# A change to a kernel

A Trainium2 kernel in Tile for eight cores. Each change is traced through the code before it is run; then its result is given, and at the end why.

## The inputs

From the reference program:

~~~python
kernel_name = 'mk_macaron_d2_jaxref_r8_38b5b1'
~~~

The reference program's inputs, by name, type and shape, before any split over the cores:

~~~text
L0_attn_x: bfloat16 [8, 256, 128]
L0_attn_w_q: bfloat16 [128, 128]
L0_attn_w_k: bfloat16 [128, 128]
L0_attn_w_v: bfloat16 [128, 128]
L0_attn_w_o: bfloat16 [128, 128]
L0_ffn_W_in: bfloat16 [128, 128]
L0_ffn_in_norm_w: bfloat16 [128]
L0_ffn_Wr: bfloat16 [8, 128]
L0_ffn_expert_bias: bfloat16 [8]
L0_ffn_Wg: bfloat16 [8, 512, 128]
L0_ffn_Wu: bfloat16 [8, 512, 128]
L0_ffn_Wd: bfloat16 [8, 128, 512]
L0_ffn_enorm_w: bfloat16 [8, 128]
L0_ffn_out_norm_w: bfloat16 [128]
L0_ffn_W_out: bfloat16 [128, 128]
L1_attn_W_uv: bfloat16 [128, 256]
L1_attn_W_o: bfloat16 [128, 128]
L1_attn_rpe_in_w: bfloat16 [1, 32]
L1_attn_rpe_hid_w: bfloat16 [3, 32, 32]
L1_attn_rpe_ln_g: bfloat16 [3, 32]
L1_attn_rpe_ln_b: bfloat16 [3, 32]
L1_attn_rpe_out_w: bfloat16 [32, 128]
L1_attn_decay_gamma: bfloat16 [128]
L1_ffn_W_r: bfloat16 [128, 128]
L1_ffn_W_k: bfloat16 [128, 128]
L1_ffn_W_v: bfloat16 [128, 128]
L1_ffn_mu_r: bfloat16 [128]
L1_ffn_mu_k: bfloat16 [128]
~~~

## The kernel

This version passes the check below.

~~~python
import numpy as np
import ml_dtypes
import concourse.bass as bass
from concourse import mybir
F32 = mybir.dt.float32
BF = mybir.dt.bfloat16
I32 = mybir.dt.int32
U32 = mybir.dt.uint32
ALU = mybir.AluOpType
ACT = mybir.ActivationFunctionType
AX = mybir.AxisListType
LN_EPS = 1e-5
RMS_EPS = float(np.finfo(np.float32).eps)
SCALE = 8 ** -0.5
V_SCALE, SUM_MIN, SUM_MAX = 2.0 ** -20, 1e-33, 1e31
def input_shard_spec():
    return {"L0_attn_x": (("core_a", "core_b", "hbm"), None, None)}
def _consts():
    n = np.arange(256)[:, None].astype(np.float64)
    f = np.arange(256)[None, :] + 0.5
    th = 2 * np.pi * n * f / 512
    C, S = np.cos(th), np.sin(th)
    fwd = np.concatenate([C, -S], axis=1)
    inv = np.concatenate([C, -S], axis=1).T / 256.0
    bf = ml_dtypes.bfloat16
    fwd = fwd.reshape(128, 1024)
    inv = inv.reshape(4, 128, 128, 2).transpose(1, 0, 3, 2).reshape(128, 1024)
    big = np.concatenate([fwd, inv], axis=1).astype(bf)
    p = np.arange(128)
    ncol = np.stack([2 * p, 2 * p + 1], axis=1)
    mask = np.stack([((p % 32) // 8 == j) for j in range(4)], axis=1)
    iota8 = np.tile(np.arange(8), (128, 1))
    f32c = np.concatenate([ncol, mask, iota8], axis=1).astype(np.float32)
    return big, f32c
def kernel(tc, ins, outs):
    nc = tc.nc
    out = outs[0]
    bigc, f32c = _consts()
    bigc_d = nc.inline_tensor(bigc, name="bigc")
    f32c_d = nc.inline_tensor(f32c, name="f32c")
    V, A, G, T, S = nc.vector, nc.scalar, nc.gpsimd, nc.tensor, nc.sync
    with tc.sbuf_pool(name="w", bufs=1) as wp, tc.sbuf_pool(name="sm", bufs=2) as sm, \
            tc.sbuf_pool(name="act", bufs=3) as ap_, tc.psum_pool(name="ps", bufs=4) as pp:
        def ps(shape, dt=F32, tag="g"):
            return pp.tile(shape, dt, name="ps_" + tag, tag=tag, bufs={"g": 2, "u": 3, "y": 2, "o": 1}[tag])
        x = wp.tile([128, 2, 128], F32, name="x")
        xb = wp.tile([128, 2, 128], BF, name="xb")
        S.dma_start(out=xb[:], in_=ins["L0_attn_x"][0].rearrange("(p c) d -> p c d", c=2))
        cf = wp.tile([128, f32c.shape[1]], F32, name="cf")
        cb = wp.tile([128, bigc.shape[1]], BF, name="cb")
        w_n = wp.tile([128, 9, 128], BF, name="w_n")
        wr_n = wp.tile([8, 128], BF, name="wr_n")
        rows = wp.tile([8, 128], BF, name="rows")
        ncol, mask, iota8 = cf[:, 0:2], cf[:, 2:6], cf[:, 6:14]
        Fwd = cb[:, 0:1024].rearrange("p (c f) -> p c f", c=2)
        Inv = cb[:, 1024:2048].rearrange("p (t n) -> p t n", t=4)
        A.dma_start(out=w_n[:, 0, :], in_=ins["L0_ffn_W_in"][:, :])
        A.dma_start(out=cf[:], in_=f32c_d[:, :])
        tc.keep_in_program_order(A.preload_act_table(ACT.Silu))
        idf_t = wp.tile([128, 128], F32, name="idf")
        idb_t = wp.tile([128, 128], BF, name="idb")
        idf, idb = idf_t[:], idb_t[:]
        G.memset(idf, 0.0)
        G.affine_select(out=idf, in_=idf, compare_op=ALU.not_equal, fill=1.0, base=0, pattern=[[-1, 128]],
                        channel_multiplier=1)
        V.tensor_copy(idb, idf)
        ebias = wp.tile([128, 8], BF, name="ebias")
        hidb = wp.tile([32, 3, 32], BF, name="hidb")
        outw = wp.tile([32, 128], BF, name="outw")
        lngb = wp.tile([128, 6, 32], BF, name="lngb")
        winb = wp.tile([128, 1, 32], BF, name="winb")
        gmr = wp.tile([1, 128], BF, name="gmr")
        for o_, i_ in ((rows[0:1, :], ins["L0_ffn_in_norm_w"][None, :]),
                       (wr_n[:], ins["L0_ffn_Wr"][:, :]),
                       (ebias[:], ins["L0_ffn_expert_bias"][:].partition_broadcast(128)),
                       (winb[:], ins["L1_attn_rpe_in_w"][:, :].partition_broadcast(128)),
                       (lngb[:, 0:3, :], ins["L1_attn_rpe_ln_g"][:, :].partition_broadcast(128)),
                       (lngb[:, 3:6, :], ins["L1_attn_rpe_ln_b"][:, :].partition_broadcast(128)),
                       (hidb[:], ins["L1_attn_rpe_hid_w"].rearrange("l f o -> f l o")),
                       (outw[:], ins["L1_attn_rpe_out_w"][:, :]),
                       (gmr[:], ins["L1_attn_decay_gamma"][None, :])):
            G.dma_start(out=o_, in_=i_)
        gT, uT, dT = [], [], []
        enw = wp.tile([128, 8, 128], BF, name="enw")
        for e in range(4):
            g_ = wp.tile([128, 8, 128], BF, name=f"wgT{e}")
            u_ = wp.tile([128, 8, 128], BF, name=f"wuT{e}")
            d_ = wp.tile([128, 4, 256], BF, name=f"wdT{e}")
            for t_, nme in ((g_, "L0_ffn_Wg"), (u_, "L0_ffn_Wu")):
                S.dma_start_transpose(t_[:].rearrange("p c f -> p (c f)"),
                                      ins[nme][2 * e:2 * e + 2].rearrange("e f d -> (e f) d"))
            S.dma_start_transpose(d_[:], ins["L0_ffn_Wd"][2 * e:2 * e + 2].rearrange("e d f -> (e d) f"))
            gT.append(g_); uT.append(u_); dT.append(d_)
            if e == 0:
                S.dma_start(out=enw[:], in_=ins["L0_ffn_enorm_w"][:, :].partition_broadcast(128))
        for i, nme in enumerate(["L0_ffn_out_norm_w", "L1_ffn_mu_r", "L1_ffn_mu_k"]):
            S.dma_start(out=rows[1 + i:2 + i, :], in_=ins[nme][None, :])
        S.dma_start(out=cb[:, 0:2048], in_=bigc_d[:, 0:2048])
        for i, nme in enumerate(["L0_ffn_W_out", "L0_attn_w_q", "L0_attn_w_k", "L0_attn_w_v", "L0_attn_w_o",
                                 "L1_ffn_W_r", "L1_ffn_W_k", "L1_ffn_W_v"]):
            S.dma_start(out=w_n[:, 1 + i, :], in_=ins[nme][:, :])
        wuv = wp.tile([128, 256], BF, name="wuv")
        S.dma_start(out=wuv[:], in_=ins["L1_attn_W_uv"][:, :])
        wo1 = wp.tile([128, 128], BF, name="wo1")
        S.dma_start(out=wo1[:], in_=ins["L1_attn_W_o"][:, :])
        mhalf = wp.tile([128, 64], F32, name="mhalf")
        G.memset(mhalf[:], -0.5)
        onesd = wp.tile([128, 2], BF, name="onesd")
        G.memset(onesd[:], 1.0 / 128)
        V.tensor_copy(x[:], xb[:])
        wst = sm.tile([128, 6], F32, name="wst")
        wmv = sm.tile([128, 2], F32, name="wmv")
        wic = sm.tile([128, 128], F32, name="wic")
        V.bn_stats(wst[:], w_n[:, 0, :])
        V.bn_aggr(wmv[:], wst[:])
        V.tensor_scalar(wic[:], w_n[:, 0, :], wmv[:, 0:1], None, ALU.subtract)
        wip = ps([128, 128], tag="g")
        T.transpose(wip[:], wic[:], idf)
        w_inT = wp.tile([128, 128], F32, name="w_inT")
        A.copy(w_inT[:], wip[:])
        pwr = ps([128, 16], BF, "g")
        T.transpose(pwr[:, 0:8], wr_n[:], idb[0:8, 0:8])
        wrT = wp.tile([128, 8], F32, name="wrT")
        A.copy(wrT[:], pwr[:, 0:8])
        T.transpose(pwr[:, 8:9], rows[0:1, :], idb[0:1, 0:1])
        cols = wp.tile([128, 4], F32, name="cols")
        gmc = wp.tile([128, 1], F32, name="gmc")
        T.transpose(pwr[:, 10:11], gmr[:], idb[0:1, 0:1])
        inwc = wp.tile([128, 1], F32, name="inwc")
        A.copy(inwc[:], pwr[:, 8:9])
        A.copy(gmc[:], pwr[:, 10:11])
        inw = inwc[:]
        onw, mur, muk = (cols[:, i:i + 1] for i in range(1, 4))
        onwh = wp.tile([128, 1], F32, name="onwh")
        mur1 = wp.tile([128, 2], F32, name="mur1")
        W = {}
        def tr4(g0, names, tag):
            tp = ps([128, 4, 128], BF, tag)
            wt = wp.tile([128, 4, 128], BF, name="wt%d" % g0)
            for i in range(4):
                T.transpose(tp[:, i, :], w_n[:, g0 + i, :], idb)
            V.tensor_copy(wt[:], tp[:])
            for i in range(4):
                W[names[i]] = wt[:, i, :]
        def scaled(src, sc, nme):
            o = wp.tile([128, 128], BF, name=nme)
            V.tensor_scalar_mul(o[:], src, sc)
            W[nme] = o[:]
        def weights_a():
            tr4(1, ("w_outT", "wqT", "wkT", "wvT"), "g")
            pc = ps([128, 8], BF, "g")
            T.transpose(pc[:, 0:4], rows[0:4, :], idb[0:4, 0:4])
            V.tensor_copy(cols[:], pc[:, 0:4])
            V.tensor_scalar_mul(onwh[:], onw, 0.5)
            scaled(W["w_outT"], onwh[:], "w_outS")
        def weights_b():
            tr4(5, ("woT", "wr", "wk", "wv"), "y")
            V.tensor_scalar(mur1[:], cols[:, 2:4], -1.0, 1.0, ALU.mult, ALU.add)
            scaled(W["wr"], mur, "wrA"), scaled(W["wr"], mur1[:, 0:1], "wrB")
            scaled(W["wk"], muk, "wkA"), scaled(W["wk"], mur1[:, 1:2], "wkB")
            scaled(W["wv"], 0.25, "wvR")
            cj = wp.tile([128, 128], BF, name="cj")
            V.tensor_scalar_add(cj[:], idb, -1.0 / 128)
            wp_ = ps([128, 128], tag="y")
            T.matmul(wp_[:], cj[:], wuv[:, 128:256], start=True, stop=True)
            wvc = wp.tile([128, 128], BF, name="wvc")
            V.tensor_copy(wvc[:], wp_[:])
            W["wvc"] = wvc[:]
        def rsqrt(o, i, eps):
            shp = list(o.shape)
            V.tensor_scalar_add(o, i, eps)
            n = int(np.prod(shp[1:]))
            e_ = mhalf[:, 0:n]
            if len(shp) == 3:
                e_ = e_.rearrange("p (a b) -> p a b", a=shp[1])
            return G.tensor_tensor(o, o, e_, ALU.pow)
        Tr2 = wp.tile([128, 4, 128], F32, name="Tr2")
        TiN = wp.tile([128, 4, 128], F32, name="TiN")
        def position_kernel():
            def silu2(o, src, shape):
                th = sm.tile(shape, F32, name="th_rpe%d" % shape[0])
                A.activation(th[:], src, ACT.Tanh, scale=0.5)
                V.scalar_tensor_tensor(o, th[:], 1.0, src, ALU.add, ALU.mult)
            def normed(h, i):
                st = sm.tile([128, 2, 6], F32, name="st_r")
                mv = sm.tile([128, 2, 2], F32, name="mv_r")
                rs = sm.tile([128, 2], F32, name="rs_r")
                hn = sm.tile([128, 2, 32], F32, name="hn_r")
                hb = sm.tile([128, 2, 32], BF, name="hb_r")
                for c in range(2):
                    V.bn_stats(st[:, c, :], h[:, c, :])
                for c in range(2):
                    V.bn_aggr(mv[:, c, :], st[:, c, :])
                rsqrt(rs[:], mv[:, :, 1], 4 * LN_EPS)
                for c in range(2):
                    V.tensor_scalar(hn[:, c, :], h[:, c, :], mv[:, c, 0:1], rs[:, c:c + 1], ALU.subtract, ALU.mult)
                V.tensor_mul(hn[:], hn[:], lngb[:, i:i + 1, :].to_broadcast([128, 2, 32]))
                V.tensor_add(hb[:], hn[:], lngb[:, 3 + i:4 + i, :].to_broadcast([128, 2, 32]))
                return hb
            gp = wp.tile([128, 256], F32, name="gp")
            g2 = wp.tile([128, 8], F32, name="g2")
            A.activation(g2[:, 0:1], gmc[:], ACT.Tanh, scale=0.5)
            V.tensor_scalar(g2[:, 0:1], g2[:, 0:1], 0.005, 0.995, ALU.mult, ALU.add)
            G.memset(gp[:, 0:1], 1.0)
            for k in range(8):
                w_ = 1 << k
                V.tensor_scalar_mul(gp[:, w_:2 * w_], gp[:, 0:w_], g2[:, k:k + 1])
                if k < 7:
                    V.tensor_mul(g2[:, k + 1:k + 2], g2[:, k:k + 1], g2[:, k:k + 1])
            h0 = sm.tile([128, 2, 32], F32, name="h0_rpe")
            for c in range(2):
                V.tensor_scalar_mul(h0[:, c, :], winb[:, 0, :], ncol[:, c:c + 1])
            h = sm.tile([128, 2, 32], F32, name="h_rpe")
            silu2(h[:], h0[:], [128, 2, 32])
            hb = normed(h, 0)
            yield
            for i in range(3):
                hp = ps([32, 2, 128], BF, "y")
                for c in range(2):
                    T.transpose(hp[:, c, :], hb[:, c, :], idb)
                hT = sm.tile([32, 2, 128], BF, name="hT_r")
                V.tensor_copy(hT[:], hp[:])
                yield
                if i < 2:
                    op = ps([128, 2, 32], tag="y")
                    for c in range(2):
                        T.matmul(op[:, c, :], hT[:, c, :], hidb[:, i, :], start=True, stop=True)
                    h = sm.tile([128, 2, 32], F32, name="h_rpe")
                    silu2(h[:], op[:], [128, 2, 32])
                    hb = normed(h, i + 1)
                else:
                    op = ps([32, 2, 128], tag="g")
                    T.matmul(op[:], hidb[:, i, :], hT[:], start=True, stop=True)
                    h = sm.tile([32, 2, 128], BF, name="h3_rpe")
                    silu2(h[:], op[:], [32, 2, 128])
                yield
            tp = ps([128, 256], tag="g")
            T.matmul(tp[:], outw[:], h[:], start=True, stop=True)
            td = sm.tile([128, 256], BF, name="td")
            V.scalar_tensor_tensor(td[:].rearrange("d (c p) -> d c p", c=2), tp[:].rearrange("d (c p) -> d c p", c=2),
                                   0.5, gp[:].rearrange("d (p c) -> d c p", c=2), ALU.mult, ALU.mult)
            yield
            tq = ps([128, 2, 128], BF, "g")
            for c in range(2):
                T.transpose(tq[:, c, :], td[:, 128 * c:128 * c + 128], idb)
            tdec = sm.tile([128, 2, 128], BF, name="tdec")
            V.tensor_copy(tdec[:], tq[:])
            yield
            tf = ps([128, 4, 128], tag="g")
            for t in range(4):
                for c in range(2):
                    T.matmul(tf[:, t, :], Fwd[:, c, 128 * t:128 * t + 128], tdec[:, c, :], start=c == 0, stop=c == 1)
            A.copy(Tr2[:, 0:2, :], tf[:, 0:2, :])
            A.mul(TiN[:, 0:2, :], tf[:, 2:4, :], -1.0)
            A.copy(TiN[:, 2:4, :], tf[:, 2:4, :])
            G.tensor_copy(Tr2[:, 2:4, :], Tr2[:, 0:2, :])
        def layernorm_T(x, dt, hold=False, ret_rstd=False):
            st = sm.tile([128, 2, 6], F32, name="st")
            mv = sm.tile([128, 2, 2], F32, name="mv")
            rstd = sm.tile([128, 2], F32, name="rstd")
            z = sm.tile([128, 2, 128], dt, name="z" + dt.name)
            for c in range(2):
                V.bn_stats(st[:, c, :], x[:, c, :])
                V.bn_aggr(mv[:, c, :], st[:, c, :])
            last = rsqrt(rstd[:], mv[:, :, 1], LN_EPS)
            if hold:
                tc.hold_ready_signals([list(range(8))], behind=last.ins)
            p_ = ps([128, 2, 128], dt, "y")
            for c in range(2):
                V.tensor_scalar(z[:, c, :], x[:, c, :], mv[:, c, 0:1], rstd[:, c:c + 1], ALU.subtract, ALU.mult)
                T.transpose(p_[:, c, :], z[:, c, :], idf if dt == F32 else idb)
            return (p_, rstd) if ret_rstd else p_
        def new_x():
            return sm.tile([128, 2, 128], F32, name="xr")
        def moe(x, xb_in=None, hook=None):
            st = sm.tile([128, 2, 6], F32, name="st")
            mv = sm.tile([128, 2, 2], F32, name="mv")
            ve = sm.tile([128, 2], F32, name="ve")
            if xb_in is None:
                xp = ps([128, 2, 128])
            else:
                xp = ps([128, 2, 128], BF)
            zT = sm.tile([128, 2, 128], F32, name="zTf")
            for c in range(2):
                T.transpose(xp[:, c, :], (x if xb_in is None else xb_in)[:, c, :], idf if xb_in is None else idb)
            A.copy(zT[:], xp[:])
            for c in range(2):
                V.bn_stats(st[:, c, :], x[:, c, :])
                V.bn_aggr(mv[:, c, :], st[:, c, :])
            V.tensor_scalar(ve[:], mv[:, :, 1], LN_EPS, RMS_EPS, ALU.add, ALU.mult)
            ri = sm.tile([128, 2], F32, name="ri")
            hs = sm.tile([128, 2, 128], F32, name="hs")
            sq = sm.tile([128, 2, 128], BF, name="sqh")
            hT = sm.tile([128, 256], BF, name="hT")
            hTf = sm.tile([128, 256], F32, name="hTf")
            hps = [ps([128, 128], tag="u") for _ in range(2)]
            for c in range(2):
                T.matmul(hps[c][:], zT[:, c, :], w_inT[:], start=True, stop=True)
                A.activation(sq[:, c, :], hps[c][:], ACT.Square, scale=128 ** -0.5, accum_out=ri[:, c:c + 1])
            G.tensor_add(ri[:], ri[:], ve[:])
            G.tensor_tensor(ri[:], ri[:], mhalf[:, 0:2], ALU.pow)
            hts = [ps([128, 128], tag="y") for _ in range(2)]
            for c in range(2):
                V.tensor_scalar_mul(hs[:, c, :], hps[c][:], ri[:, c:c + 1])
                T.transpose(hts[c][:], hs[:, c, :], idf)
            V.tensor_scalar_mul(hT[:, 0:128], hts[0][:], inw)
            A.mul(hT[:, 128:256], hts[1][:], inw)
            V.tensor_scalar_mul(hTf[:, 128:256], hts[1][:], inw)
            A.mul(hTf[:, 0:128], hts[0][:], inw)
            gt = sm.tile([128, 2, 8], F32, name="gt")
            def router():
                lp = ps([128, 2, 8])
                for c in range(2):
                    T.matmul(lp[:, c, :], hTf[:, 128 * c:128 * c + 128], wrT[:], start=True, stop=True)
                lg = sm.tile([128, 2, 8], F32, name="lg")
                lb = sm.tile([128, 2, 8], F32, name="lb")
                V.tensor_copy(lg[:], lp[:])
                G.tensor_add(lb[:], lg[:], ebias[:, None, :].to_broadcast([128, 2, 8]))
                m8 = sm.tile([128, 2, 8], F32, name="m8")
                ix = sm.tile([128, 2, 8], U32, name="ix")
                ixf = sm.tile([128, 2, 8], F32, name="ixf")
                for c in range(2):
                    V.max(m8[:, c, :], lb[:, c, :])
                    V.max_index(ix[:, c, :], m8[:, c, :], lb[:, c, :])
                G.tensor_copy(ixf[:], ix[:])
                o1 = sm.tile([128, 2, 8], F32, name="o1")
                o2 = sm.tile([128, 2, 8], F32, name="o2")
                D = sm.tile([128, 2, 8], F32, name="D")
                M = sm.tile([128, 2, 8], F32, name="M")
                io = iota8[:, None, :].to_broadcast([128, 2, 8])
                V.tensor_tensor(o1[:], io, ixf[:, :, 0:1].to_broadcast([128, 2, 8]), ALU.is_equal)
                V.tensor_tensor(o2[:], io, ixf[:, :, 1:2].to_broadcast([128, 2, 8]), ALU.is_equal)
                G.tensor_sub(D[:], o1[:], o2[:])
                G.tensor_add(M[:], o1[:], o2[:])
                dl = sm.tile([128, 2, 8], F32, name="dl")
                G.tensor_mul(dl[:], D[:], lg[:])
                ds = sm.tile([128, 2], F32, name="ds")
                V.reduce_sum(ds[:], dl[:], AX.X)
                A.activation(ds[:], ds[:], ACT.Tanh, scale=0.5)
                G.tensor_mul(gt[:], D[:], ds[:, :, None].to_broadcast([128, 2, 8]))
                G.tensor_add(gt[:], gt[:], M[:])
                G.tensor_scalar_mul(gt[:], gt[:], 0.5)
            ot = ps([128, 256], tag="o")
            ss = sm.tile([128, 8, 2], F32, name="ss")
            act, yps, tmps = {}, {}, {}
            def gate_up(e, hf):
                gp = ps([128, 2, 256])
                up = ps([128, 2, 256], tag="u")
                for w, o in ((gT, gp), (uT, up)):
                    for j in range(2):
                        T.matmul(o[:, j, :], w[e // 2][:, 4 * (e % 2) + 2 * hf + j, :], hT[:], start=True, stop=True)
                return gp, up
            def silu_mul(e, hf, gp, up):
                sg = ap_.tile([128, 2, 256], BF, name="sg")
                A.activation(sg[:], gp[:], ACT.Silu)
                V.tensor_mul(act[e][:, 2 * hf:2 * hf + 2, :], sg[:], up[:])
            def down(e):
                yps[e] = yp = ps([128, 2, 128], tag="y")
                for c in range(2):
                    for k in range(4):
                        T.matmul(yp[:, c, :], act[e][:, k, 128 * c:128 * c + 128],
                                 dT[e // 2][:, k, 128 * (e % 2):128 * (e % 2) + 128], start=k == 0, stop=k == 3)
            def squares(e):
                for c in range(2):
                    junk = ap_.tile([128, 128], BF, name="junk")
                    A.activation(junk[:], yps[e][:, c, :], ACT.Square, scale=128 ** -0.5, accum_out=ss[:, e, c:c + 1])
            def scales(e):
                sc = ap_.tile([128, 2], F32, name="sc")
                rsqrt(sc[:], ss[:, e, :], RMS_EPS)
                G.tensor_mul(sc[:], sc[:], gt[:, :, e])
                return sc
            def weighted(e, sc):
                tmps[e] = []
                for c in range(2):
                    tmp = ap_.tile([128, 128], BF, name="tmp%d" % c)
                    V.scalar_tensor_tensor(tmp[:], yps[e][:, c, :], sc[:, c:c + 1], enw[:, e, :], ALU.mult, ALU.mult)
                    tmps[e].append(tmp)
            def combine(e):
                for c in range(2):
                    T.matmul(ot[:, 128 * c:128 * c + 128], tmps[e][c][:], idb, start=(e == 0 and c == 0),
                             stop=(e == 7 and c == 1), skip_group_check=True)
            scs = {}
            with tc.manual_schedule(engines={mybir.EngineType.PE, mybir.EngineType.Activation, mybir.EngineType.DVE}):
                for e in range(8):
                    act[e] = ap_.tile([128, 4, 256], BF, name="a")
                    gu0 = gate_up(e, 0)
                    silu_mul(e, 0, *gu0)
                    if e == 0:
                        router()
                    if e >= 2:
                        weighted(e - 2, scs[e - 2])
                    if e >= 1:
                        down(e - 1)
                        squares(e - 1)
                        scs[e - 1] = scales(e - 1)
                    gu1 = gate_up(e, 1)
                    silu_mul(e, 1, *gu1)
                    if e >= 2:
                        combine(e - 2)
                    if hook is not None:
                        hook(e)
                down(7)
                squares(7)
                scs[7] = scales(7)
                weighted(6, scs[6])
                combine(6)
                weighted(7, scs[7])
                combine(7)
            oT = sm.tile([128, 256], BF, name="oT")
            so = sm.tile([128, 256], BF, name="so")
            fp = ps([128, 2, 129], tag="y")
            xn = new_x()
            r = sm.tile([128, 2], F32, name="r_o")
            V.tensor_copy(oT[:], ot[:])
            V.tensor_mul(so[:], oT[:], oT[:])
            for c in range(2):
                cs = slice(128 * c, 128 * c + 128)
                T.matmul(fp[:, c, 128:129], so[:, cs], onesd[:, 0:1], start=True, stop=True)
            for c in range(2):
                cs = slice(128 * c, 128 * c + 128)
                T.matmul(fp[:, c, 0:128], oT[:, cs], W["w_outS"], start=True, stop=True)
            rsqrt(r[:], fp[:, :, 128], RMS_EPS)
            for c in range(2):
                V.scalar_tensor_tensor(xn[:, c, :], fp[:, c, 0:128], r[:, c:c + 1], x[:, c, :], ALU.mult, ALU.add)
            return xn
        def attention(x):
            zp = layernorm_T(x, BF)
            zT = sm.tile([128, 256], BF, name="zT")
            V.tensor_copy(zT[:], zp[:].rearrange("p c t -> p (c t)"))
            kp = ps([128, 256], tag="g")
            qp = ps([128, 256], tag="g")
            vp = ps([128, 2, 128], tag="u")
            T.matmul(kp[:], W["wkT"], zT[:], start=True, stop=True)
            T.matmul(qp[:], W["wqT"], zT[:], start=True, stop=True)
            for c in range(2):
                T.matmul(vp[:, c, :], zT[:, 128 * c:128 * c + 128], W["wvT"], start=True, stop=True)
            qT = sm.tile([128, 256], BF, name="qT")
            kT = sm.tile([128, 256], BF, name="kT")
            kM = sm.tile([128, 4, 256], BF, name="kM")
            va = sm.tile([128, 2, 16, 9], BF, name="va")
            G.memset(va[:], V_SCALE)
            A.copy(qT[:], qp[:])
            V.tensor_scalar_mul(kM[:, 0, :], kp[:], mask[:, 0:1])
            V.tensor_copy(kT[:], kp[:])
            for j in range(1, 4):
                V.tensor_scalar_mul(kM[:, j, :], kT[:], mask[:, j:j + 1])
            V.tensor_scalar_mul(va[:, :, :, 0:8], vp[:].rearrange("p c (h d) -> p c h d", h=16), V_SCALE)
            xn = wp.tile([128, 2, 128], F32, name="x_at")
            def project(o):
                cat = sm.tile([128, 2, 128], BF, name="cat")
                rc = sm.tile([128, 2, 16], F32, name="rc")
                cp2 = ps([128, 2, 128], BF, "y")
                cT = sm.tile([128, 256], BF, name="cT")
                fp = ps([128, 2, 128], tag="y")
                V.reciprocal(rc[:], o[:, :, :, 8])
                V.tensor_mul(cat[:].rearrange("p c (h d) -> p c h d", h=16), o[:, :, :, 0:8],
                             rc[:, :, :, None].to_broadcast([128, 2, 16, 8]))
                for c in range(2):
                    T.transpose(cp2[:, c, :], cat[:, c, :], idb)
                V.tensor_copy(cT[:], cp2[:].rearrange("p c t -> p (c t)"))
                for c in range(2):
                    T.matmul(fp[:, c, :], cT[:, 128 * c:128 * c + 128], W["woT"], start=True, stop=True)
                V.tensor_add(xn[:], fp[:], x[:])
            P = wp.tile([128, 16, 2, 256], BF, name="P")
            op = ps([128, 2, 16, 9], tag="o")
            def scores(i):
                sp = [ps([128, 2, 256], tag="gu"[i % 2]) for _ in range(2)]
                j = i // 2
                for kc in range(2):
                    for k in range(2):
                        g = 2 * (i % 2) + k
                        gs = slice(32 * g, 32 * g + 32)
                        T.matmul(sp[k][:, kc, :], kM[gs, j, 128 * kc:128 * kc + 128], qT[gs, :],
                                 start=True, stop=True, tile_position=(32 * g, 0))
                return sp
            next(pk)
            order = tc.manual_schedule(engines={mybir.EngineType.PE, mybir.EngineType.Activation,
                                                 mybir.EngineType.DVE})
            order.__enter__()
            nxt = scores(0)
            for i in range(8):
                sp, nxt = nxt, (scores(i + 1) if i < 7 else None)
                for k in range(2):
                    hh = 4 * (2 * (i % 2) + k) + i // 2
                    A.activation(P[:, hh, :, :], sp[k][:], ACT.Exp, scale=SCALE)
                    for qc in range(2):
                        for kc in range(2):
                            T.matmul(op[:, qc, hh, :], P[:, hh, kc, 128 * qc:128 * qc + 128], va[:, kc, hh, :],
                                     start=kc == 0, stop=kc == 1)
                if i == 0:
                    weights_b()
                if i in (1, 2, 4, 5, 7):
                    next(pk)
            order.__exit__(None, None, None)
            sums = sm.tile([128, 32], F32, name="sums")
            ok = sm.tile([128, 32], F32, name="ok")
            okb = sm.tile([128, 32], BF, name="okb")
            cnt = sm.tile([1, 1], F32, name="cnt")
            bad = sm.tile([1, 1], I32, name="bad")
            V.tensor_copy(sums[:].rearrange("p (c h) -> p c h", c=2), op[:, :, :, 8])
            okl = sm.tile([128, 32], F32, name="okl")
            G.tensor_scalar(ok[:], sums[:], SUM_MAX, None, ALU.is_le)
            G.tensor_scalar(okl[:], sums[:], SUM_MIN, None, ALU.is_ge)
            G.tensor_mul(okb[:], ok[:], okl[:])
            cnt_p = ps([1, 32], tag="g")
            T.matmul(cnt_p[:], onesd[:, 0:1], okb[:], start=True, stop=True)
            V.reduce_sum(cnt[:], cnt_p[:], AX.X)
            V.tensor_scalar(bad[:], cnt[:], 31.999, None, ALU.is_lt)
            project(op)
            tc.keep_in_program_order(A.preload_act_table(ACT.Silu))
            flag = nc.values_load(bad[0:1, 0:1], min_val=0, max_val=1)
            with tc.If(flag > 0):
                o2 = wp.tile([128, 2, 16, 9], F32, name="o_exact")
                mx = wp.tile([128, 2, 16], F32, name="mx")
                nm = wp.tile([128, 2, 16], BF, name="nm")
                nmT = wp.tile([128, 2, 128], BF, name="nmT")
                G.memset(nmT[:], 0.0)
                oq = ps([128, 2, 16, 9], tag="o")
                nT = ps([16, 2, 128], BF, "g")
                sx = [ps([128, 2, 256], tag="y") for _ in range(2)]
                sem = {k: tc.alloc_semaphore("fb_" + k) for k in ("pe", "dve", "act")}
                n = dict(pe=0, dve=0, act=0)
                def tick(k, ins):
                    n[k] += 1
                    ins.then_inc(sem[k], 1)
                with tc.tile_critical(name="exact_softmax"):
                    for i in range(16):
                        g, qc, j2 = i // 4, (i // 2) % 2, i % 2
                        gs = slice(32 * g, 32 * g + 32)
                        if i >= 2:
                            T.wait_ge(sem["dve"], i - 1)
                        tick("pe", T.matmul(sx[i % 2][:], qT[gs, 128 * qc:128 * qc + 128],
                                            kM[gs, 2 * j2:2 * j2 + 2, :], start=True, stop=True,
                                            tile_position=(32 * g, 0)))
                        V.wait_ge(sem["pe"], i + 1)
                        tick("dve", V.reduce_max(mx[:, qc, 4 * g + 2 * j2:4 * g + 2 * j2 + 2], sx[i % 2][:], AX.X))
                    V.wait_ge(sem["dve"], 16)
                    tick("dve", V.tensor_scalar_mul(nm[:], mx[:], -1.0))
                    T.wait_ge(sem["dve"], 17)
                    for qc in range(2):
                        mm = T.transpose(nT[:, qc, :], nm[:, qc, :], idb)
                    tick("pe", mm)
                    V.wait_ge(sem["pe"], n["pe"])
                    tick("dve", V.tensor_copy(nmT[0:16, :, :], nT[:]))
                    T.wait_ge(sem["dve"], 18)
                    A.preload_act_table(ACT.Exp)
                    for hh in range(16):
                        g, j = hh // 4, hh % 4
                        gs = slice(32 * g, 32 * g + 32)
                        sp = sx[hh % 2]
                        if hh >= 2:
                            T.wait_ge(sem["act"], hh - 1)
                        for kc in range(2):
                            T.matmul(sp[:, kc, :], kM[gs, j, 128 * kc:128 * kc + 128], qT[gs, :],
                                     start=kc == 0, stop=False, tile_position=(32 * g, 0), skip_group_check=True)
                        mm = T.matmul(sp[:], idb[:, hh:hh + 1].to_broadcast([128, 128]),
                                      nmT[:].rearrange("h c q -> h (c q)")[:, None, :].to_broadcast([128, 2, 256]),
                                      start=False, stop=True, skip_group_check=True)
                        tick("pe", mm)
                        A.wait_ge(sem["pe"], n["pe"])
                        tick("act", A.activation(P[:, hh, :, :], sp[:], ACT.Exp, scale=SCALE))
                        T.wait_ge(sem["act"], hh + 1)
                        for qc in range(2):
                            for kc in range(2):
                                mm = T.matmul(oq[:, qc, hh, :], P[:, hh, kc, 128 * qc:128 * qc + 128],
                                              va[:, kc, hh, :], start=kc == 0, stop=kc == 1)
                    tick("pe", mm)
                    V.wait_ge(sem["pe"], n["pe"])
                    tick("dve", V.tensor_copy(o2[:], oq[:]))
                    V.wait_ge(sem["dve"], n["dve"])
                    A.preload_act_table(ACT.Silu)
                project(o2)
            return xn
        def rwkv(x, xn, hold=False):
            zp = layernorm_T(x, BF, hold)
            zT = sm.tile([128, 260], BF, name="zTp")
            G.memset(zT[:, 129:130], 0.0)
            V.tensor_copy(zT[:].rearrange("p (c t) -> p c t", c=2)[:, :, 0:128], zp[:])
            cur = (zT[:, 0:128], zT[:, 130:258])
            prv = (zT[:, 129:257], zT[:, 0:128])
            kp = ps([128, 256], tag="u")
            rp = ps([128, 2, 128], tag="u")
            for c in range(2):
                T.matmul(kp[:, 128 * c:128 * c + 128], W["wkA"], cur[c], start=True, stop=False)
                T.matmul(kp[:, 128 * c:128 * c + 128], W["wkB"], prv[c], start=False, stop=True)
            for c in range(2):
                T.matmul(rp[:, c, :], cur[c], W["wrA"], start=True, stop=False)
                T.matmul(rp[:, c, :], prv[c], W["wrB"], start=False, stop=True)
            ka = sm.tile([128, 256], BF, name="ka")
            kr = sm.tile([128, 256], BF, name="kr")
            A.activation(kr[:], kp[:], ACT.Relu)
            V.tensor_mul(ka[:], kr[:], kr[:])
            th = sm.tile([128, 2, 128], F32, name="th")
            A.activation(th[:], rp[:], ACT.Tanh, scale=0.5)
            vp = ps([128, 2, 128])
            for c in range(2):
                T.matmul(vp[:, c, :], ka[:, 128 * c:128 * c + 128], W["wvR"], start=True, stop=True)
            kv = sm.tile([128, 2, 128], F32, name="kv")
            V.scalar_tensor_tensor(kv[:], th[:], 1.0, vp[:], ALU.add, ALU.mult)
            V.tensor_add(xn[:], kv[:], x[:])
            return xn
        def toeplitz(x):
            xp = ps([128, 2, 128], tag="g")
            xT = sm.tile([128, 256], BF, name="xT")
            for c in range(2):
                T.transpose(xp[:, c, :], x[:, c, :], idf)
            A.copy(xT[:], xp[:].rearrange("p c t -> p (c t)"))
            vp = ps([128, 2, 128], tag="u")
            for c in range(2):
                T.matmul(vp[:, c, :], xT[:, 128 * c:128 * c + 128], W["wvc"], start=True, stop=True)
            zp, rstd = layernorm_T(x, BF, ret_rstd=True)
            v = sm.tile([128, 2, 128], BF, name="v_t")
            for c in range(2):
                A.activation(v[:, c, :], vp[:, c, :], ACT.Silu, scale=rstd[:, c:c + 1])
            zT = sm.tile([128, 256], BF, name="zT")
            V.tensor_copy(zT[:], zp[:].rearrange("p c t -> p (c t)"))
            up = ps([128, 256], tag="g")
            T.matmul(up[:], wuv[:, 0:128], zT[:], start=True, stop=True)
            u = sm.tile([128, 256], F32, name="u_t")
            A.activation(u[:], up[:], ACT.Silu)
            vf = ps([128, 4, 128], tag="u")
            for t in range(4):
                for c in range(2):
                    T.matmul(vf[:, t, :], Fwd[:, c, 128 * t:128 * t + 128], v[:, c, :], start=c == 0, stop=c == 1)
            p1 = sm.tile([128, 4, 128], BF, name="p1")
            p2 = sm.tile([128, 4, 128], BF, name="p2")
            V.tensor_mul(p1[:], vf[:], Tr2[:])
            V.tensor_mul(p2[:, 0:2, :], vf[:, 2:4, :], TiN[:, 0:2, :])
            V.tensor_mul(p2[:, 2:4, :], vf[:, 0:2, :], TiN[:, 2:4, :])
            o = ps([128, 256], tag="u")
            for i, p_ in enumerate((p1, p2)):
                for t in range(4):
                    T.matmul(o[:], p_[:, t, :], Inv[:, t, :], start=(i == 0 and t == 0), stop=(i == 1 and t == 3))
            uo = sm.tile([128, 256], BF, name="uo")
            V.tensor_mul(uo[:], u[:], o[:])
            fp = ps([128, 2, 128], tag="y")
            xn = new_x()
            for c in range(2):
                T.matmul(fp[:, c, :], uo[:, 128 * c:128 * c + 128], wo1[:], start=True, stop=True)
            V.tensor_add(xn[:], fp[:], x[:])
            return xn
        pk = position_kernel()
        def hook1(e):
            if e == 6:
                weights_a()
        def hook2(e):
            if 1 <= e <= 4:
                next(pk, None)
        x = moe(x, xb_in=xb, hook=hook1)
        tc.keep_in_program_order(A.preload_act_table(ACT.Exp))
        x = attention(x)
        x = moe(x, hook=hook2)
        x = rwkv(x, new_x(), hold=True)
        x = toeplitz(x)
        fin = wp.tile([128, 2, 128], BF, name="fin")
        rwkv(x, fin)
        every = wp.tile([128, 8, 256], BF, name="every")
        with tc.collective(replica_groups=[list(range(8))], shared_outs=[every[:]], sems=1) as cc:
            (recv,) = cc.sems
            cc.remote_dma_broadcast_einops(every[:], fin[:].rearrange("p c d -> p (c d)"), remote_sem=recv,
                                           repeat="R p f -> S p R f")
            cc.wait_inc(recv, 16, acquire=[every[:]])
        S.dma_start(out=out[:, :, :].rearrange("r (p c) d -> p r c d", c=2),
                    in_=every[:].rearrange("p r (c d) -> p r c d", c=2))
~~~

## The check

Each version is built for the chip and then run in the instruction-level simulator with its race detector on. The run must end, and the outputs must be finite and agree with the reference within bounds. A version can fail by a data race, a semaphore race, a deadlock, NaN or inf, wrong values, a read of memory that it has not written, or a refusal by the build. The simulator fills memory that was never written with NaN and refuses most reads of bytes that still belong to an earlier tile. Tile gives a tile its slot at its first write; tiles of one tag take their slots in the order in which the code first writes them, while other ready work may be reordered; a deadlock over slots is found when the kernel is built.

## Change 1, to the kernel above

~~~diff
--- before.py
+++ after.py
@@ -315,6 +315,7 @@
                 lg = sm.tile([128, 2, 8], F32, name="lg")
                 lb = sm.tile([128, 2, 8], F32, name="lb")
                 V.tensor_copy(lg[:], lp[:])
+                yield
                 G.tensor_add(lb[:], lg[:], ebias[:, None, :].to_broadcast([128, 2, 8]))
                 m8 = sm.tile([128, 2, 8], F32, name="m8")
                 ix = sm.tile([128, 2, 8], U32, name="ix")
@@ -323,6 +324,7 @@
                     V.max(m8[:, c, :], lb[:, c, :])
                     V.max_index(ix[:, c, :], m8[:, c, :], lb[:, c, :])
                 G.tensor_copy(ixf[:], ix[:])
+                yield
                 o1 = sm.tile([128, 2, 8], F32, name="o1")
                 o2 = sm.tile([128, 2, 8], F32, name="o2")
                 D = sm.tile([128, 2, 8], F32, name="D")
@@ -334,15 +336,17 @@
                 G.tensor_add(M[:], o1[:], o2[:])
                 dl = sm.tile([128, 2, 8], F32, name="dl")
                 G.tensor_mul(dl[:], D[:], lg[:])
+                yield
                 ds = sm.tile([128, 2], F32, name="ds")
                 V.reduce_sum(ds[:], dl[:], AX.X)
                 A.activation(ds[:], ds[:], ACT.Tanh, scale=0.5)
                 G.tensor_mul(gt[:], D[:], ds[:, :, None].to_broadcast([128, 2, 8]))
                 G.tensor_add(gt[:], gt[:], M[:])
                 G.tensor_scalar_mul(gt[:], gt[:], 0.5)
+                yield
             ot = ps([128, 256], tag="o")
             ss = sm.tile([128, 8, 2], F32, name="ss")
-            act, yps, tmps = {}, {}, {}
+            act, yps = {}, {}
             def gate_up(e, hf):
                 gp = ps([128, 2, 256])
                 up = ps([128, 2, 256], tag="u")
@@ -365,47 +369,49 @@
                     junk = ap_.tile([128, 128], BF, name="junk")
                     A.activation(junk[:], yps[e][:, c, :], ACT.Square, scale=128 ** -0.5, accum_out=ss[:, e, c:c + 1])
             def scales(e):
-                sc = ap_.tile([128, 2], F32, name="sc")
-                rsqrt(sc[:], ss[:, e, :], RMS_EPS)
-                G.tensor_mul(sc[:], sc[:], gt[:, :, e])
-                return sc
-            def weighted(e, sc):
-                tmps[e] = []
-                for c in range(2):
-                    tmp = ap_.tile([128, 128], BF, name="tmp%d" % c)
-                    V.scalar_tensor_tensor(tmp[:], yps[e][:, c, :], sc[:, c:c + 1], enw[:, e, :], ALU.mult, ALU.mult)
-                    tmps[e].append(tmp)
+                rs = ap_.tile([128, 2], F32, name="rs")
+                G.tensor_scalar(rs[:], ss[:, e, :], RMS_EPS, -0.5, ALU.add, ALU.pow)
+                dgs[e] = dg = ap_.tile([128, 2, 128], BF, name="dg")
+                for c in range(2):
+                    G.tensor_scalar(dg[:, c, :], idb, rs[:, c:c + 1], gt[:, c, e:e + 1], ALU.mult, ALU.mult)
+            def weighted(e):
+                yws[e] = yw = ap_.tile([128, 2, 128], BF, name="yw")
+                V.tensor_mul(yw[:], yps[e][:], enw[:, e:e + 1, :].to_broadcast([128, 2, 128]))
             def combine(e):
                 for c in range(2):
-                    T.matmul(ot[:, 128 * c:128 * c + 128], tmps[e][c][:], idb, start=(e == 0 and c == 0),
+                    T.matmul(ot[:, 128 * c:128 * c + 128], yws[e][:, c, :], dgs[e][:, c, :], start=(e == 0 and c == 0),
                              stop=(e == 7 and c == 1), skip_group_check=True)
-            scs = {}
+            dgs, yws = {}, {}
+            rt = router()
             with tc.manual_schedule(engines={mybir.EngineType.PE, mybir.EngineType.Activation, mybir.EngineType.DVE}):
                 for e in range(8):
                     act[e] = ap_.tile([128, 4, 256], BF, name="a")
                     gu0 = gate_up(e, 0)
+                    if e == 0:
+                        next(rt)
+                    gu1 = gate_up(e, 1)
                     silu_mul(e, 0, *gu0)
-                    if e == 0:
-                        router()
-                    if e >= 2:
-                        weighted(e - 2, scs[e - 2])
+                    if e < 2:
+                        next(rt)
                     if e >= 1:
                         down(e - 1)
+                    if e >= 3:
+                        combine(e - 3)
+                    silu_mul(e, 1, *gu1)
+                    if e == 0:
+                        next(rt)
+                    if e >= 1:
                         squares(e - 1)
-                        scs[e - 1] = scales(e - 1)
-                    gu1 = gate_up(e, 1)
-                    silu_mul(e, 1, *gu1)
-                    if e >= 2:
-                        combine(e - 2)
+                        scales(e - 1)
+                        weighted(e - 1)
                     if hook is not None:
                         hook(e)
                 down(7)
                 squares(7)
-                scs[7] = scales(7)
-                weighted(6, scs[6])
-                combine(6)
-                weighted(7, scs[7])
-                combine(7)
+                scales(7)
+                weighted(7)
+                for e in (5, 6, 7):
+                    combine(e)
             oT = sm.tile([128, 256], BF, name="oT")
             so = sm.tile([128, 256], BF, name="so")
             fp = ps([128, 2, 129], tag="y")
~~~

### Trace

**Step 1. Hunks in order.**
- Hunks 1–3 put four `yield`s into `router()`. It becomes a generator over `lp` (tag g), `lg`, `lb`, `ix`, `ixf`, `D`, `M`, `dl`, `ds` and `gt`.
- `tmps` leaves the dictionary line.
- `scales` now writes `rs` [128,2] F32 and `dg` [128,2,128] BF on GpSimd. `weighted` writes `yw` [128,2,128] BF on VectorE. `combine` multiplies `yws[e]` by `dgs[e]` into `ot` (tag o).
- The expert loop is reordered: both `gate_up`s come first, then `silu_mul`, router pieces, `down(e-1)`, `combine(e-3)`, and `squares`/`scales`/`weighted` of `e-1`. The tail does expert 7 and then combines 5, 6, 7.

**Step 2. Does the generator run to its end, and never past it?** The yields are after `lg`, after `ixf`, after `dl`, and after the last `gt` write. The `next(rt)` calls are:
- e=0, after `gate_up(0,0)`: piece 1.
- e=0, under `if e < 2`: piece 2.
- e=0, after `silu_mul(0,1)`: piece 3.
- e=1, under `if e < 2`: piece 4.

Four calls meet four yields, so no StopIteration is raised. Piece 4 contains `G.tensor_scalar_mul(gt[:], gt[:], 0.5)`. The first reader of `gt` is `scales(0)`, later in the same trip e=1, so `gt` is complete in program order before that read.

**Step 3. Tag g, two slots.** First writes run gp(0,0), lp, gp(0,1), gp(1,0), gp(1,1), and so on.
- gp(0,0) and lp fill both slots once `xp` has been read by `A.copy(zT[:], xp[:])`.
- gp(0,1) needs a slot while gp(0,0) is still unread, since `silu_mul(0,0)` now comes later. Could PE wait on an activation queued behind it? The slot it takes is lp's, freed by `V.tensor_copy(lg[:], lp[:])`, which stands before the first `yield`. That copy depends only on lp's matmuls, already issued, so there is no cycle.
- gp(1,0) takes gp(0,0)'s slot, released by the Silu of `silu_mul(0,0)`. gp(1,1) takes gp(0,1)'s, released by `silu_mul(0,1)`. Both are in trip 0.
- Middle trip e=4: gp(4,0) and gp(4,1) replace gp(3,0) and gp(3,1), both read in trip 3. In the second call, trip 3's hook puts `tq` in between, and its reader `V.tensor_copy(tdec[:], tq[:])` is inside the same hook.

**Step 4. Tag u, three slots.** up(e,1) is the fourth tile counting from up(e-1,0). It needs up(e-1,0) read, and the multiply in `silu_mul(e-1,0)` did that one trip earlier. At e=0 the earlier u tiles are `hps[0]` and `hps[1]`, read by the Square activation and the `hs` scaling before the loop. up(0,0) and up(0,1) therefore find room.

**Step 5. Tag y, two slots.** `hts` are read by the four `hT`/`hTf` writes before the loop. yps(0) is written at e=1 and read there by `squares(0)` and `weighted(0)`. yps(1) follows at e=2, yps(2) at e=3, each finished within its trip. yps(7) is finished by `weighted(7)` before `fp` needs a slot. The old code held a y tile one trip longer, so demand falls.

**Step 6. Hooks.** hook1 at e=6 runs `weights_a`, which needs two g tiles. Both gp tiles of trip 6 are read by then, and `tp` and `pc` are each copied out by VectorE before gp(7,·).

For hook2, attention makes 1+5 `next(pk)` calls, which reach the yield after hT at i=2. Trips 1–4 then run the `op`, `tp`, `tq` and `tf` pieces, all tag g, and each piece reads its PSUM tile before it ends. The slot order is consistent with program order on the three scheduled engines.

**Step 7. Rotating SBUF tiles, `bufs=3`.** combine lags weighted by more than before, so is `yw` reused too early?
- yw(0), yw(1), yw(2) are written in trips 1, 2, 3.
- yw(3), in trip 4, takes yw(0)'s slot. `combine(0)` ran in trip 3.
- yw(6), in trip 7, takes yw(3)'s, read by `combine(3)` in trip 6.
- yw(7), in the tail, takes yw(4)'s, read by `combine(4)` in trip 7.

`dg` has the same spacing; GpSimd lies outside the manual schedule, but the slot dependence holds it. `rs` is read at once by the two dg writes. For `a`, act(3) is first written in trip 3 and replaces act(0), which `down(0)` read in trip 1. `sg` is read inside its own call.

**Step 8. Are all halves of act present for `down`?** `down(e-1)` in trip e reads four k blocks. Blocks 0–1 came from `silu_mul(e-1,0)` and 2–3 from `silu_mul(e-1,1)`, both in trip e-1. `down(7)` follows the loop. Nothing unwritten is read.

**Step 9. Values.** The old product was `tmp.T @ I`, with tmp scaled per token. The new one is `yw.T @ dg`, where dg[p,j] = idb[p,j]·rs[p]·gt[p]. Output column j is yw[j,:]·rs[j]·gt[j], the same [d, token] result. `rs` is (ss+RMS_EPS)^-0.5, matching `rsqrt`. Off-diagonal terms are 0 times finite numbers. The diagonal rounds rs·gt to bf16, and yw rounds once as tmp did. That adds about 2^-9 relative per expert, comparable with the bf16 rounding already in `oT`.

**Step 10. The accumulation in `ot`.** Combines run 0..4 in trips 3..7, then 5, 6, 7. The only start is e=0, c=0. The Trainium skill's PSUM page says that this clears the bits of the whole bank over the written quadrants, so e=0, c=1 overwrites its disjoint columns and later matmuls add. No other start touches that bank meanwhile, because tag o has one slot. Stop is on the last matmul.

**Step 11. Operand legality.** `V.tensor_mul(yw[:], yps[e][:], enw...)` has one PSUM input and one SBUF input. GpSimd reads only `ss`, `idb`, `rs` and `gt`, all SBUF. The two pointer scalars `rs[:, c:c+1]` and `gt[:, c, e:e+1]` are both [128,1] F32. `pow` as the second op of a GpSimd `tensor_scalar` is new; the kernel has used it only through `tensor_tensor`. The skill does not say whether that form is refused, so some doubt remains. Matmul operands are bf16 on both sides.

**Step 12. Races and space.** `ss` slices written by `accum_out` precede GpSimd's read of them, and that read is a tracked tile dependency. ScalarE's squares and VectorE's `weighted` both read the yps bank, and bank tracking orders them. dg is written by GpSimd alone and read by PE through the same tracked tile. SBUF grows by about 1.5 KiB per partition.

**Step 13. Weighing.** No cycle, stale slot or missing writer appears. The riskiest new access is gp(0,1) reusing lp's bank, closed by `V.tensor_copy(lg[:], lp[:])` before the first yield. The remaining doubt is the immediate `pow` on GpSimd. The forecast is a pass.

Verdict before the run: it passes the check (chance of passing: 87 in 100).

### Result

The version was refused by the build.

~~~text
AssertionError: tensor_scalar on nc.gpsimd: op0=add and op1=pow must each be one of bypass, add, subtract, mult, max, min, is_equal, is_gt, is_ge, is_le, is_lt, the Pool engine's TENSOR_SCALAR op set (neuron-cc: NCC_IXCG966 "Instruction engine check failed (Pool)"; a bit-vector op pair is a Vector-engine-only form there, NCC_IBIR766). not_equal and the bit-vector ops run on nc.vector.tensor_scalar; divide, pow, mod and abs_max on neither engine's tensor_scalar
~~~

## Trying a fix

The build refuses a `tensor_scalar` on `nc.gpsimd` whose op0 is add and op1 is pow, because pow is outside the Pool engine's TENSOR_SCALAR op set. The change set this off in `scales(e)` with `G.tensor_scalar(rs[:], ss[:, e, :], RMS_EPS, -0.5, ALU.add, ALU.pow)`. Step 11 named this form, but left it as a doubt. A repair must supply the same (ss+RMS_EPS)^-0.5 without pow as a `tensor_scalar` op, and VectorE's form is refused too. The kernel's `rsqrt` already takes pow through `G.tensor_tensor` with `mhalf`. Splitting the line into an add and that pow keeps the scale chain on GpSimd. The other new `G.tensor_scalar`, which writes `dg`, uses mult twice and is in the allowed set.

~~~diff
--- before.py
+++ after.py
@@ -371,5 +371,6 @@
             def scales(e):
                 rs = ap_.tile([128, 2], F32, name="rs")
-                G.tensor_scalar(rs[:], ss[:, e, :], RMS_EPS, -0.5, ALU.add, ALU.pow)
+                G.tensor_scalar(rs[:], ss[:, e, :], RMS_EPS, None, ALU.add)
+                G.tensor_tensor(rs[:], rs[:], mhalf[:, 0:2], ALU.pow)
                 dgs[e] = dg = ap_.tile([128, 2, 128], BF, name="dg")
                 for c in range(2):
~~~

Both replacement forms already occur in the passing kernel, and `mhalf` is filled with -0.5 before the loop. Shapes match at [128, 2], no tile is added, and the in-place pow is a tracked dependency on one engine and the same partitions. What remains is what the refusal may have hidden: the two pointer scalars of the `dg` write, the bf16 rounding of rs times gt, or a slot order in the new loop. None looks faulty, so a pass is likely. Chance of passing: 87 in 100.

The patched version passed the check.

The run confirms that the split clears the refusal and that the rest of the change passes, though not on a chip, where the patch was not run. For the check it cures the fault; all that it gives up is the single fused instruction, and no other line needs mending. The forecast's "Both replacement forms already occur" holds for pow, but the printed one-op GpSimd `tensor_scalar` lines use `ALU.is_le` and `ALU.is_ge`, not add.

## Why change 1 failed

The rule that decides the case is the builder's: each op of a GpSimd `tensor_scalar` has to be in that instruction's own op set, and an op that is allowed in `tensor_tensor` need not be. The op set comes from the message; that `tensor_tensor` takes `pow` is shown by the passing kernel. Before the change these lines were protected by `rsqrt`, which adds the epsilon on VectorE and raises to the power with two tensor operands.

On a chip. The build refuses this version, so no program exists and nothing reaches a chip.

The trace in hindsight. Step 11 met the line and left it as "some doubt", and step 13 forecast a pass. The doubt was about the right form but was weighed too lightly.

The printed code held a strong hint. The kernel allocates `mhalf`, fills it with `G.memset(mhalf[:], -0.5)`, and spends a separate instruction in both `rsqrt` and the `ri` computation to raise to -0.5. A constant tile for a scalar exponent suggests that an immediate `pow` was not available. The hint does not prove the rule, which needs the builder's op list.

Step 3's finding of no cycle and the slot counts of steps 3 to 7 agree with the patched version passing the check. Step 5's claim that y demand falls also fits the code: the last read of yps(e) is now in the trip that writes it, where the old `weighted` came one trip later.

To carry over. When a change writes a GpSimd `tensor_scalar`, with one op or two, check each op against the Pool list, on which `pow` does not appear. Moving it to VectorE's `tensor_scalar` does not help, since the message rules out `pow` there too. If the passing code keeps a constant tile to feed `tensor_tensor` with that op, treat an immediate form of it as probably refused.
